# A change to a kernel

A Trainium2 kernel in raw Bass. Each change is traced through the code before it is run; then its result is given, and at the end why.

## The inputs

From the reference program:

~~~python
kernel_name = 'mk_adaln_d2_jaxref_r8_8c1278'
~~~

The reference program's inputs, by name, type and shape:

~~~text
L0_attn_x: float32 [8, 256, 128]
L0_attn_W_dkv: float32 [128, 32]
L0_attn_W_uk: float32 [32, 512]
L0_attn_W_uv: float32 [32, 512]
L0_attn_W_dq: float32 [128, 64]
L0_attn_W_uq: float32 [64, 512]
L0_attn_W_qr: float32 [64, 256]
L0_attn_W_kr: float32 [128, 32]
L0_attn_W_out: float32 [512, 128]
L0_attn_idx_wq: float32 [128, 256]
L0_attn_idx_wk: float32 [128, 64]
L0_attn_idx_w: float32 [4]
L0_attn_raw_delta: float32 [16]
L0_ffn_wqkv: float32 [2, 128, 1536]
L0_ffn_q_scale: float32 [2, 64]
L0_ffn_k_scale: float32 [2, 64]
L0_ffn_wo: float32 [2, 512, 128]
L0_ffn_ln_g: float32 [2, 128]
L0_ffn_ln_b: float32 [2, 128]
L0_ffn_w1: float32 [2, 128, 682]
L0_ffn_b1: float32 [2, 682]
L0_ffn_w2: float32 [2, 341, 128]
L0_ffn_b2: float32 [2, 128]
L0_c: float32 [8, 128]
L0_wmod: float32 [128, 768]
L1_attn_W_qkv: float32 [384, 128]
L1_attn_b_qkv: float32 [384]
L1_attn_W_out: float32 [128, 128]
L1_attn_b_out: float32 [128]
L1_ffn_gate_w: float32 [16, 128]
L1_ffn_expert_bias: float32 [16]
L1_ffn_w_gate: float32 [16, 128, 128]
L1_ffn_w_up: float32 [16, 128, 128]
L1_ffn_w_down: float32 [16, 128, 128]
L1_ffn_shared_gate_w: float32 [128, 128]
L1_ffn_shared_up_w: float32 [128, 128]
L1_ffn_shared_down_w: float32 [128, 128]
L1_c: float32 [8, 128]
L1_wmod: float32 [128, 768]
~~~

## The kernel

This version passes the check below. Parts that the changes do not touch are left out, as marked.

~~~python
import collections
import math
from contextlib import ExitStack
import numpy as np
import concourse.bass as bass
from concourse import mybir
F32 = mybir.dt.float32
BF16 = mybir.dt.bfloat16
U32 = mybir.dt.uint32
ALU = mybir.AluOpType
ACT = mybir.ActivationFunctionType
AX = mybir.AxisListType
P = 128
B, L, D = 8, 256, 128
NS = 2
ROUNDS = B // NS
NT = L // P
H, DH, DR, DC, DQ = 8, 64, 32, 32, 64
IH = 4
LW, RANKS = 64, 32
GT = L - LW
GP = 4
NG = GT // GP
GF = DC + 2 * DR
WIN = 64
HID = 341
HC = [128, 128, 85]
E1, TOPK = 16, 8
H1, D1, HR = 16, 8, 16
WMAX = 192
EXCLUDED, FORWARD, TAKEN = -3.0e38, -1.0e30, -3.4e38
MASKED = -1.0e30
SCALE_A = float(DH + DR) ** -0.5
SCALE_1 = 1.0 / math.sqrt(D1)
ROUTE = 2.826
PACKED = {"ident": (P,), "mask_i": (LW + RANKS + WMAX,), "source": (2,), "cT": (2, B), "w_kv": (DC + DR,),
# ... lines 37 to 39 left out
PACKED_LOADS = 2
LN_AND_EXP = "natural_log_exp_and_others"
LN_SHIFT = 65536.0
def shape_constants():
# ... lines 44 to 52 left out
    rank = np.arange(LW, LW + RANKS).astype(f)[None, :] * np.tile(theta, 2)[:, None]
# ... lines 54 to 65 left out
    sign = np.concatenate([-np.ones(DH // 2), np.ones(DH // 2)])
# ... lines 67 to 86 left out
LAYER = [("Q0", 3.5), ("Q1", 4.0), ("Q2", 3.5), ("Q3", 4.0), ("Q4", 2.5),
         ("W0", 2.5), ("W1", 3.3), ("W2", 3.3), ("W3", 3.5), ("W4", 3.0), ("W5", 2.0), ("M0", 2.2)]
SLOTS = ([("F0", 1.2), ("N0a", 1.2), ("N0b", 2.0), ("F1", 3.5), ("F2", 2.2), ("F3", 2.5), ("F4", 2.8), ("F5", 2.8),
# ... lines 90 to 99 left out
HALVED = {
# ... lines 101 to 107 left out
SPLIT = sorted(set(sum(HALVED.values(), [])))
SLOTS = [part for name, us in SLOTS for part in ([(name, us / 2), (name + "+", us / 2)] if name in SPLIT else [(name, us)])]
LAG = 45.0
def slot_order():
    where = [0.0, LAG]
    left = [[(name, us) for r in range(ROUNDS) for name, us in SLOTS] for s in range(NS)]
    gathered = 0
    order = []
    while any(left):
        ready = [s for s in range(NS) if left[s]]
        can = []
        for s in ready:
            name = left[s][0][0]
            turn = gathered % NS == s
            if name == "F9" and not turn:
                continue
            can.append(s)
        s = min(can, key=lambda i: where[i])
        name, us = left[s].pop(0)
        if name == "G7":
            gathered += 1
            where[1 - s] = where[1 - s] if left[1 - s] and left[1 - s][0][0] != "F9" else max(where[1 - s], where[s])
        where[s] += us
        order.append((s, name))
    return order
BUSY = ["1" * 400] * NS
def parts(engine, stream):
    whole = [name for name in SPLIT if name not in HALVED[engine]]
    for name in [name for name, _ in SLOTS * ROUNDS if name[-1] != "+" or name[:-1] not in whole]:
        if name in whole and name[0] != "X":
            yield name
            next(stream)
        else:
            assert next(stream) == name
            yield name
        if name in whole:
            yield name + "+"
GATHERED = ["gscore_mm", "gathT_mm"]
EXPERT_MM = ["e_gate", "e_gate", "e_up", "e_up"]
IN_ORDER = {
# ... lines 148 to 175 left out
GROUP = {name: group for group, names in IN_ORDER.items() for name in names}
ALONE = {"x_loaded": 16, "kv_split": 5, "q_ready": 2, "idx_saved": 32, "idx_part0": 16, "idx_part1": 16, "idx_part2": 16, "gsc_saved": 192, "gsc_back0": 64,
# ... lines 178 to 181 left out
    def __init__(self, sig, s):
        self.sig, self.s, self.r, self.sent = sig, s, 0, collections.Counter()
    def at(self, name, n, r=None):
        r = self.r if r is None else r
        if name in ALONE:
            return self.sig(f"{name}{self.s}"), ALONE[name] * r + n
        group = IN_ORDER[GROUP[name]]
        if n == 0:
            r, n = r - 1, group.count(name)
        places = [i + 1 for i, other in enumerate(group) if other == name]
        return self.sig(f"{GROUP[name]}{self.s}"), len(group) * r + places[n - 1]
    def one(self, name):
        if name in ALONE:
            return self.sig(f"{name}{self.s}"), 1
        group = IN_ORDER[GROUP[name]]
        assert group[self.sent[GROUP[name]] % len(group)] == name, name
        self.sent[GROUP[name]] += 1
        return self.sig(f"{GROUP[name]}{self.s}"), 1
class Steps:
    def __init__(self, eng, sem):
        self.eng, self.sem, self.n = eng, sem, 0
    def mark(self, ins):
        ins.then_inc(self.sem, 1)
        self.n += 1
        return self.n
    def wait(self, n=None):
        self.eng.wait_ge(self.sem, self.n if n is None else n)
    def link(self, ins):
        self.mark(ins)
        self.wait()
ARENA = 12320
class Views:
    def __init__(self, base):
        def part(first, n, rows=P):
            return base[0:rows, first:first + n]
        def three(first, a, n, rows=P):
            return part(first, a * n, rows).rearrange("p (a n) -> p a n", a=a)
        def four(first, a, c, n, rows=P):
            return part(first, a * c * n, rows).rearrange("p (a c n) -> p a c n", a=a, c=c)
        self.xT, self.fT, self.sh = (part(L * i, L) for i in range(3))
# ... lines 222 to 274 left out
def program(nc, A, out, idx_scratch, score_scratch):
    ctx = ExitStack()
    with ctx:
        def sb(name, shape, dt=F32):
            return ctx.enter_context(nc.sbuf_tensor(name, shape, dt))
        sems = {}
        def sig(name):
            if name not in sems:
                sems[name] = ctx.enter_context(nc.semaphore(name))
            return sems[name]
        late_loads = []
        def weight(name, shape, to):
            t = sb("w_" + name, shape)
            to.append((t[tuple(slice(None) for _ in shape)], A[name]))
            return t
        packed_loads, absorb_loads, table_loads = [], [], []
# ... lines 291 to 295 left out
        def packed(name):
            first = sum(width[n] for n in list(PACKED)[:list(PACKED).index(name)])
            view = all_packed[:, first:first + width[name]]
            axes = "abc"[:len(PACKED[name])]
            return view.rearrange(f"p ({' '.join(axes)}) -> p {' '.join(axes)}", **dict(zip(axes, PACKED[name])))
# ... lines 301 to 308 left out
        w_q2 = weight("w_q2", [DQ, H * DC + H * DR], absorb_loads)
# ... lines 310 to 337 left out
        hot = [hot_ring[:, 0, :], hot_ring[:, 1, :], idxb[:, 0:LW * RANKS], idxb[:, LW * RANKS:2 * LW * RANKS]]
        def staged(first, *widths):
            ends = np.cumsum([first, *widths]).tolist()
            return [arena[1][:, a:c] for a, c in zip(ends, ends[1:])]
        wmod, uqT, ukT, uvT, w_out0 = staged(768, 12 * D, 512, 256, 1024, 1024)
        (xpos, qk_scale, rope_cos, rope_sin, rope_t, mask_a, mask_w, rank_a, rank_b, rank_t, delta_row, w1o, delta_col, ang, dcol,
         c_act, c_den, mod_tmp, b1out) = staged(8736, 512, 512, 96, 96, 192, 320, 320, 32, 32, 32, 16, 128, 1, 128, 8, 16, 16, 64, 1)
        wmod = wmod.rearrange("p (l n) -> p l n", l=2)
        uqT, ukT, uvT, w_out0 = (t[0:DH].rearrange("p (h n) -> p h n", h=H) for t in (uqT, ukT, uvT, w_out0))
# ... lines 347 to 352 left out
        c_act, c_den = (t.rearrange("p (i n) -> p i n", i=2) for t in (c_act, c_den))
        mod_tmp = mod_tmp.rearrange("p (i j b) -> p i j b", i=2, j=4)
# ... lines 355 to 369 left out
        modT = sb("modT", [P, 12, B])
# ... lines 371 to 385 left out
        ps = ctx.enter_context(nc.psum_tensor("ps", [P, 8, 512], F32))
        def cols(k):
            return slice(P * k, P * k + P)
        def keys(T):
            return P if T == 0 else WMAX
        def key_cols(T):
            return slice(0, P) if T == 0 else slice(LW, L)
        def bc(ap, axis, n):
            v = ap.unsqueeze(axis)
            shape = list(v.shape)
            shape[axis] = n
            return v.broadcast_to(shape)
        def banks(s):
            return [ps[:, 4 * s + i, :] for i in range(4)]
        def before_in_gather(s, r):
            return (1 - s, r) if s else ((1 - s, r - 1) if r else None)
        block = ctx.enter_context(nc.Block())
        def sync_stream(sp, s):
# ... lines 404 to 406 left out
            for r in range(ROUNDS):
                b = NS * r + s
                of.r = r
                for name, _ in SLOTS:
# ... lines 411 to 428 left out
                    if name in ("G3", "G5", "G7"):
# ... lines 430 to 432 left out
                        for q in range(4):
                            sp.dma_start(to[q], m.gsc[32 * q:32 * q + 32, n, :]).then_inc(sig(f"gsc_saved{s}"), 16)
                    if name in ("G4", "G6", "A0"):
                        n = ("G4", "G6", "A0").index(name)
# ... lines 437 to 452 left out
        def _(sp):
            sp.dma_start(delta_row, A["raw_delta"].to_broadcast([P, DR // 2])).then_inc(sig("delta_loaded"), 16)
            sp.dma_start(delta_col, A["delta_col"]).then_inc(sig("delta_loaded"), 16)
            for dst, src in packed_loads:
                sp.dma_start(dst, src).then_inc(sig("packed_loaded"), 16)
            sp.dma_start(mem[0].x_tok, A["x"][0, :, :].rearrange("(t p) d -> p t d", p=P)).then_inc(sig("x_loaded0"), 16)
            sp.dma_start(wmod, A["wmod"]).then_inc(sig("wmod_loaded"), 16)
            for dst, src in absorb_loads:
                sp.dma_start(dst, src).then_inc(sig("absorb_loaded"), 16)
            sp.dma_start(mem[1].x_tok, A["x"][1, :, :].rearrange("(t p) d -> p t d", p=P)).then_inc(sig("x_loaded1"), 16)
            for dst, src in table_rows:
                n = dst.shape[-1] if len(dst.shape) == 2 else dst.shape[1] * dst.shape[2]
                flat = dst if len(dst.shape) == 2 else dst.rearrange("p a n -> p (a n)")
                sp.dma_start(flat, src.to_broadcast([P, n])).then_inc(sig("table_loaded"), 16)
            for dst, src in table_loads:
                sp.dma_start(dst, src).then_inc(sig("table_loaded"), 16)
            for dst, src in late_loads:
                sp.dma_start(dst, src).then_inc(sig("late_loaded"), 16)
            streams = [parts("sp", sync_stream(sp, s)) for s in range(NS)]
            for s, name in slot_order():
                assert next(streams[s]) == name
            for s in range(NS):
                sp.wait_ge(sig(f"y_stored{s}"), 16 * ROUNDS)
        def tensor_stream(pe, s):
# ... lines 477 to 480 left out
            busy = iter(BUSY[s])
            def keep_busy(to):
                for _ in range(int(next(busy), 36)):
                    mm(to, still[:, 0:P], still, start=True, stop=True)
            def ln_center(n, src):
                mm(bank[1][:, 0:L], center_mat[:, :], src, start=True, stop=True).then_inc(*one("ln_center"))
            def ln_var(n):
                keep_busy(bank[2][:, 0:L])
                pe.wait_ge(*at("ln_squared", n + 1))
                mm(bank[2][:, 0:L], mean_mat[:, :], m.sq, start=True, stop=True).then_inc(*one("ln_var"))
# ... lines 491 to 546 left out
            def turn_probs(g, u, probs, tail):
                T = u // 2
# ... lines 549 to 560 left out
            def values_wait(g, u):
                if u > 0:
                    pe.wait_ge(*at("u_out", 4 * g + u))
                if u >= 2:
                    pe.wait_ge(*at("u_pt_dve", 2 * g + u - 1))
                keep_busy(bank[3][:, 0:L])
                pe.wait_ge(*at("u_pt_act", 4 * g + u + 1))
            def att_values(u):
                T, PT = u // 2, m.PTa[u % 2]
                values_wait(0, u)
                for h in range(4):
                    lat = m.kvsrc[:, 0, 0:DC] if T == 0 else m.ckv_b
                    last = mm(bank[3][32 * h:32 * h + 32, 0:P], lat, PT[:, cols(h)], start=True, stop=(T == 0))
                if T == 1:
                    for h in range(4):
                        rows_ = slice(64 * (h % 2), 64 * (h % 2) + 64)
                        last = mm(bank[3][32 * h:32 * h + 32, 0:P], m.ckv_c[rows_, :], PT[rows_, 512 + P * (h // 2):640 + P * (h // 2)],
                                  start=False, stop=True)
                last.then_inc(*one("u_pv"))
            def turn_gathered():
                pe.wait_ge(*at("u_prob", 4))
                for h in range(H):
                    for T in range(2):
                        rows_, to, n = (slice(LW, P), 0, 16) if T == 0 else (slice(0, P), 16, 32)
                        for t in range(GP):
                            last = mm(bank[1][RANKS * t:RANKS * t + RANKS, NG * h + to:NG * h + to + n],
                                      m.probs_a[T][rows_, h, keys(T):], ident[rows_, rows_.start + t::GP], start=True, stop=True)
                last.then_inc(*one("xg_turned"))
            def win_scores(l, u):
                T, half = u // 2, u % 2
                n = keys(T)
                if u > 0:
                    pe.wait_ge(*at("u_bias", 4 * l + u + 4))
                for i in range(2):
                    for j in range(2):
                        rows_ = slice(DH * j, DH * j + DH)
                        last = mm(bank[j][:, n * i:n * i + n], m.qT[rows_, 2 * half + i, cols(T)],
                                  m.kT[rows_, 2 * half + i, key_cols(T)], start=True, stop=True)
                last.then_inc(*one("u_mm"))
            def win_probs(u):
                n = keys(u // 2)
                return m.probs_w[u % 3][:, 0:4 * n].rearrange("p (h n) -> p h n", h=4)[:, :, n - P:]
# ... lines 603 to 619 left out
            def layer_biases():
                for l in range(2):
                    for i in range(2):
                        for c in range(3):
                            n, c0, to = HC[c], HID * i + P * c, 6 * l + 3 * i + c
                            last = mm(bank[3][0:n, to:to + 1], w1[:, l, c0:c0 + n], ln_gb[:, l, 1:2], start=True, stop=True)
                last.then_inc(sig("b1_mm"), 1)
            def queries_keys(l, k):
                for j in range(2):
                    mm(bank[2 * k + j], m.sh[:, cols(k)], wqkv[:, l, 512 * j:512 * j + 512], start=True, stop=True)\
                        .then_inc(*one("qk_mm"))
            def values(l, c):
                mm(bank[c], m.sh[:, cols(c)], wqkv[:, l, 1024:], start=True, stop=True).then_inc(*one("v_mm"))
            def turn_queries(l, k, to):
                keep_busy(bank[to][:, 0:L])
                pe.wait_ge(*at("q_added", 2 * l + k + 1))
                for i in range(4):
                    last = pe.transpose(bank[to][:, cols(i)], m.own[k][:, cols(i)], ident[:, :])
                last.then_inc(*one("q_turn"))
            def turn_keys(l, k, to):
                keep_busy(bank[to][:, 0:L])
                pe.wait_ge(*at("k_ready", 2 * l + k + 1))
                for i in range(4):
                    last = pe.transpose(bank[to][:, cols(i)], m.own[k][:, 512 + P * i:640 + P * i], ident[:, :])
                last.then_inc(*one("k_turn"))
            def turn_q2(k):
                if k > 0:
                    pe.wait_ge(*at("qa_copied", k))
                    pe.wait_ge(*at("qb_copied", k))
                keep_busy(bank[0][:, 0:L])
                pe.wait_ge(*at("q_ready", k + 1))
                pe.wait_ge(*at("q_latent", k + 1))
                for i in range(4):
                    pe.transpose(bank[0][:, cols(i)], m.qa[k][:, 2 * i:2 * i + 2, :].rearrange("p h n -> p (h n)"), ident[:, :])
                for h in range(H):
                    last = pe.transpose(bank[1 + h // 4][0:GF, cols(h % 4)], m.qb[k][:, h, :], ident[:, :])
                last.then_inc(*one("q_turned"))
            def experts_of(i):
                return [0] if i == 0 else list(range(4 * i - 3, 4 * i + 1))
            def expert_gates(i):
                for j, e in enumerate(experts_of(i)):
                    last = mm(bank[j // 2][:, L * (j % 2):L * (j % 2) + L], experts[:, 0, e, :], m.hT, start=True, stop=True)
                    if j % 2 or i == 0:
                        last.then_inc(*one("e_gate"))
            def expert_ups(i):
                for j, e in enumerate(experts_of(i)):
                    to = bank[1] if i == 0 else bank[2 + j // 2]
                    last = mm(to[:, L * (j % 2):L * (j % 2) + L], experts[:, 1, e, :], m.hT, start=True, stop=True)
                    if j % 2 or i == 0:
                        last.then_inc(*one("e_up"))
# ... lines 670 to 672 left out
                else:
                    pe.wait_ge(*at("e_silu", 2 * i + 1))
                    keep_busy(bank[0][:, 0:L])
                pe.wait_ge(*at("e_hidden", 1 if i == 0 else 2 * i + 1))
                for j, e in enumerate(experts_of(i)):
                    for k in range(NT):
                        last = mm(bank[2 + j // 2][:, 256 * (j % 2) + P * k:256 * (j % 2) + P * k + P],
                                  m.moe_h[:, L * j + P * k:L * j + P * k + P], experts[:, 2, e, :], start=True, stop=True)
                    if j % 2 or i == 0:
                        last.then_inc(*one("e_down"))
            for r in range(ROUNDS):
                of.r = r
                b = NS * r + s
                pe.wait_ge(*at("x_loaded", 16))
                if (r, s) == (0, 1):
                    pe.wait_ge(sig("absorbed"), 1)
                if r > 0:
                    pe.wait_ge(*at("e_silu", 0))
                for k in range(NT):
                    last = pe.transpose(bank[0][:, cols(k)], m.x_tok[:, k, :], ident[:, :])
                last.then_inc(*one("x_turned"))
                yield "F0"
                keep_busy(bank[1][:, 0:L])
                pe.wait_ge(*at("xT_copied", 1))
                ln_center(0, m.xT)
                yield "N0a"
                if r > 0:
                    pe.wait_ge(*at("e_sum", 0))
                ln_var(0)
                yield "N0b"
                keep_busy(bank[0][:, 0:L])
                pe.wait_ge(*at("ln_out", 1))
                mm(bank[0][:, 0:L], w_ki[:, :], m.hT, start=True, stop=True)
                mm(bank[0][:, L:], w_qi[:, 0:P], m.hT, start=True, stop=True).then_inc(*one("a_proj"))
                for k in range(NT):
                    mm(bank[2][:, 128 * k:128 * k + 64], m.hT[:, cols(k)], w_kv[:, :], start=True, stop=True)
                mm(bank[2][:, 192:224], m.hT[:, LW:LW + P], w_kv[:, 0:DC], start=True, stop=True)
                for j in range(2):
                    rows_ = slice(LW * j, LW * j + LW)
                    mm(bank[2][rows_, 64:128], m.hT[:, P:P + LW], w_kv[:, :], start=True, stop=True)
                    last = mm(bank[2][rows_, 224:256], m.hT[:, L - LW:], w_kv[:, 0:DC], start=True, stop=True)
                last.then_inc(*one("kv_proj"))
                yield "F1"
                if r > 0:
                    pe.wait_ge(*at("e_tmp", 0))
                mm(bank[3][:, 0:L], w_qi[:, P:], m.hT, start=True, stop=True)
                mm(bank[3][0:DQ, L:], w_dq[:, :], m.hT, start=True, stop=True).then_inc(*one("a_proj"))
                yield "F1+"
                keep_busy(bank[1][:, 0:L])
                pe.wait_ge(*at("a_copied", 2))
# ... lines 723 to 729 left out
                last.then_inc(*one("iscore_mm"))
                yield "F2"
                pe.wait_ge(*at("a_copied", 3))
                if (r, s) == (0, 0):
                    pe.wait_ge(sig("absorbed"), 1)
                mm(bank[3], m.cqT[:, cols(0)], w_q2[:, :], start=True, stop=True).then_inc(*one("q2_mm"))
                yield "F3"
                pe.wait_ge(*at("ka_ready", 1))
                for k in range(NT):
# ... lines 739 to 741 left out
                pe.wait_ge(*at("q_latent", 1))
                mm(bank[3], m.cqT[:, cols(1)], w_q2[:, :], start=True, stop=True).then_inc(*one("q2_mm"))
                yield "F4"
                yield "F5"
                yield "F6"
# ... lines 747 to 809 left out
                for l in range(2):
                    if r == 0 and l == 0:
                        pe.wait_ge(sig("late_loaded"), 16 * len(late_loads))
                    if l == 0:
                        keep_busy(bank[0][:, 0:L])
# ... lines 815 to 910 left out
                for v in range(4):
                    G, T = v // 2, v % 2
# ... lines 913 to 932 left out
                def values1(G):
                    pe.wait_ge(*at("st_exp", 8 * G + 8))
                    for c in range(2):
                        for j in range(2):
                            for e in range(4):
                                last = mm(bank[0][32 * e:32 * e + 32, 0:L],
                                          m.v_own[:, c, j, P * G + 32 * e:P * G + 32 * e + 32], m.PT1[2 * G + c][:, e, j, :],
                                          start=(c == 0 and j == 0), stop=(c == 1 and j == 1))
                    last.then_inc(*one("x_pv"))
# ... lines 942 to 981 left out
                for k in range(NT):
                    pe.transpose(bank[3][:, P + P * k:P + P * k + P], m.xT[:, cols(k)], ident[:, :])
                mm(bank[3][:, 3 * P:], bc(modT[:, 11, b], 1, P), ident[:, :], start=True, stop=True).then_inc(*one("route_mm"))
                expert_gates(0)
                expert_ups(0)
# ... lines 987 to 992 left out
                        if i == 1:
                            pe.wait_ge(*at("e_hidden", 1))
                        else:
                            pe.wait_ge(*at("e_silu", 2 * i - 1))
                        expert_gates(i)
                        yield f"E{i}"
                        pe.wait_ge(*at("e_sum", i))
                        if i > 1:
                            pe.wait_ge(*at("e_tmp", i - 1))
                        expert_ups(i)
                    yield f"E{i}" + ("+" if i < 5 else "")
                yield "E6"
        @block.tensor
        def _(pe):
            mm = pe.matmul
            def absorb():
                pe.wait_ge(sig("wmod_loaded"), 16)
                pe.wait_ge(sig("c_act_ready"), 1)
                for j in range(12):
                    last = mm(ps[:, 4, B * j:B * j + B], wmod[:, j // 6, D * (j % 6):D * (j % 6) + D], c_act[:, j // 6, :],
                              start=True, stop=True)
                last.then_inc(sig("mod_mm"), 1)
                pe.wait_ge(sig("absorb_loaded"), 16 * len(absorb_loads))
                for h in range(H):
                    mm(ps[0:DQ, 5, DC * h:DC * h + DC], uqT[:, h, :], ukT[:, h, :], start=True, stop=True)
                for h in range(H):
                    mm(ps[:, 6 + h // 4, D * (h % 4):D * (h % 4) + D], uvT[:, h, :], w_out0[:, h, :], start=True, stop=True)
                mm(ps[:, 5, 256:257], w1o, b1v[:, :], start=True, stop=True).then_inc(sig("absorb_mm"), 1)
            pe.wait_ge(sig("packed_loaded"), 16 * PACKED_LOADS)
            pe.wait_ge(sig("centered"), 1)
            streams = [parts("pe", tensor_stream(pe, s)) for s in range(NS)]
            order = slot_order()
            for i, (s, name) in enumerate(order):
                if i == order.index((0, "N0b")):
                    absorb()
                assert next(streams[s]) == name
        tables = [LN_AND_EXP]
        def table(act, name):
            if tables[0] != name:
                if name == LN_AND_EXP:
                    act.preload_act_table_set(name)
                else:
                    act.preload_act_table(name)
                tables[0] = name
        def scalar_stream(act, st, s):
            m, bank = mem[s], banks(s)
            of = Signals(sig, s)
            at, one = of.at, of.one
            def copy(dst, src):
                return act.activation(dst, src, ACT.Copy)
            def ln_square(n):
                act.wait_ge(*at("ln_center", n + 1))
                act.activation(m.sq, bank[1][:, 0:L], ACT.Square).then_inc(*one("ln_squared"))
            def ln_rstd(n):
                table(act, LN_AND_EXP)
                act.wait_ge(*at("ln_var", n + 1))
                st.link(act.activation(m.rstd, bank[2][:, 0:L], ACT.Ln, bias=eps_col[:, :]))
                act.activation(m.rstd, m.rstd, ACT.Exp, scale=-0.5).then_inc(*one("ln_rstd"))
            def split_copy(i, src, n):
                if n > 0:
                    act.wait_ge(*at("kv_split", n))
                copy(m.kv_part[i], src).then_inc(*one("kv_split"))
            def query_parts(k):
                q_abs, q_mu = m.q_tmp[k][0:2]
                raw = bank[3][:, H * DC:]
                table(act, LN_AND_EXP)
                act.wait_ge(*at("q2_mm", k + 1))
# ... lines 1060 to 1065 left out
                lat = bank[3][:, 0:256].rearrange("p (h n) -> p h n", h=H)
                copy(m.qa[k][:, :, 0:DC], lat)
                copy(m.qb[k][:, :, 0:DC], lat).then_inc(*one("q_latent"))
            def queries_out(k):
                act.wait_ge(*at("q_turned", k + 1))
                copy(m.qaT[:, :, cols(k)], bank[0].rearrange("p (i n) -> p i n", i=4)).then_inc(*one("qa_copied"))
                t0, t1, p0 = (0, LW, LW) if k == 0 else (LW, GT, 0)
                for i in range(2):
                    src = bank[1 + i][0:GF, :].rearrange("p (h t) -> p t h", h=4)[:, p0:P, :]
                    ins = copy(m.qbT[:, t0:t1, 4 * i:4 * i + 4], src)
                ins.then_inc(*one("qb_copied"))
            def gathered_out(n):
                act.wait_ge(*at("gscore_mm", n + 1))
                copy(m.gsc[:, n, :], bank[2]).then_inc(*one("gsc_ready"))
                act.wait_ge(*at("gathT_mm", n + 1))
                copy(m.gathT[:, 16 * n:16 * n + 16, :], bank[3].rearrange("p (j c) -> p j c", c=DC)).then_inc(*one("gathT_ready"))
            def turned_out(g, u, dst):
                act.wait_ge(*at("u_turned", 6 * g + (1, 2, 3, 5)[u]))
                if u >= 2:
                    act.wait_ge(*at("u_pv", 4 * g + u - 1))
                copy(dst[:, 0:512], bank[2]).then_inc(*one("u_pt_act"))
            def key_squares(l, k):
                act.wait_ge(*at("qk_mm", 4 * l + 2 * k + 2))
                act.activation(m.squares[k][:, 512:], bank[2 * k + 1], ACT.Square).then_inc(*one("qk_squared"))
            def query_squares(l, k):
                act.wait_ge(*at("qk_parts", 4 * l + 2 * k + 1))
                act.activation(m.squares[k][:, 0:512], bank[2 * k], ACT.Square).then_inc(*one("qk_squared"))
            def values_out(l, c):
                act.wait_ge(*at("v_mm", 2 * l + c + 1))
                copy(m.v[:, c, :], bank[c]).then_inc(*one("v_copied"))
            def middle_values_out():
                even = bank[0][LW:P, :].rearrange("p (i j n) -> p i j n", j=2, n=DH)[:, :, 0, :]
                copy(m.v_mid, even).then_inc(*one("v_copied"))
            def rescale(l, k):
                table(act, LN_AND_EXP)
                act.wait_ge(*at("ssq_ready", 2 * l + k + 1))
                st.link(act.activation(rs[s][:, k, :], ssq[s][:, k, :], ACT.Ln, scale=LN_SHIFT))
                act.activation(rs[s][:, k, :], rs[s][:, k, :], ACT.Exp, scale=-0.5, bias=shift_col[:, :]).then_inc(*one("rs_ready"))
            def queries_turned(l, k, at_):
                act.wait_ge(*at("q_turn", 2 * l + k + 1))
                copy(m.qT[:, :, cols(k)], bank[at_].rearrange("p (i n) -> p i n", i=4)).then_inc(*one("q_copied"))
            def keys_turned(l, k, at_):
                act.wait_ge(*at("k_turn", 2 * l + k + 1))
                copy(m.kT[:, :, cols(k)], bank[at_].rearrange("p (i n) -> p i n", i=4)).then_inc(*one("k_copied"))
            for r in range(ROUNDS):
# ... lines 1111 to 1126 left out
                copy(m.qi[:, 512:768], bank[3][:, 0:L]).then_inc(*one("a_copied"))
                copy(m.cqT, bank[3][0:DQ, L:]).then_inc(*one("a_copied"))
                act.wait_ge(*at("kr_abs", 1))
                st.link(act.activation(m.kr_abs, m.kr_abs, ACT.Exp, scale=-1.0))
# ... lines 1131 to 1337 left out
        def _(act):
            st = Steps(act, sig("act_step"))
            act.wait_ge(sig("delta_loaded"), 32)
            act.activation(ang[:, 0, :], delta_row, ACT.Exp, scale=-1.0).then_inc(sig("delta_exp"), 1)
            act.activation(dcol[:, 0:1], delta_col, ACT.Exp, scale=-1.0).then_inc(sig("delta_exp"), 1)
            act.wait_ge(sig("packed_loaded"), 16 * PACKED_LOADS)
            act.activation(c_den[:, :, :], cT[:, :, :], ACT.Exp, scale=-1.0).then_inc(sig("c_exp"), 1)
            act.wait_ge(sig("delta_ready"), 2)
            for t in (ang, dcol[:, :].unsqueeze(2)):
                for i in range(2):
                    act.activation(t[:, 5 + i, :], t[:, 3 + i, :], ACT.Sin).then_inc(sig("delta_sin"), 1)
            act.preload_act_table_set(LN_AND_EXP)
            act.wait_ge(sig("cols_set"), 4)
            streams = [parts("act", scalar_stream(act, st, s)) for s in range(NS)]
            order = slot_order()
            for i, (s, name) in enumerate(order):
                if i == order.index((0, "F1")):
                    act.wait_ge(sig("absorbed"), 1)
                    for j in range(4):
                        part = slice(32 * j, 32 * j + 32)
                        ins = act.activation(w_vo4[part, :, :], w_vo[part, j::4, :], ACT.Copy)
                    ins.then_inc(sig("w_vo4_set"), 1)
                assert next(streams[s]) == name
        def vector_stream(dve, st, s):
            m, bank = mem[s], banks(s)
            of = Signals(sig, s)
            at, one = of.at, of.one
            def ln_scaled(n, dst, scale, bias):
                dve.wait_ge(*at("ln_rstd", n + 1))
                st.link(dve.tensor_tensor(dst, bank[1][:, 0:L], m.rstd, ALU.mult))
                dve.tensor_scalar(dst, dst, scale, bias, ALU.mult, ALU.add).then_inc(*one("ln_out"))
            def modulated(n, dst, c):
                ln_scaled(n, dst, modT[:, c, b:b + 1], modT[:, c - 1, b:b + 1])
            def shift():
                dve.tensor_copy(m.sh[0:64, :], m.fT[0:64, :]).then_inc(*one("shifted"))
                dve.tensor_copy(m.sh[64:P, 1:L], m.fT[64:P, 0:L - 1]).then_inc(*one("shifted"))
            def normed(g, u, probs, tail):
                dve.wait_ge(*at("u_exp", 4 * g + u + 1))
                st.link(dve.reciprocal(rl[s][:, u, :], ls[s][:, u, :]))
                first = 0 if g == 0 or u < 2 else WMAX - P
                part = probs[:, :, first:first + P]
                ins = dve.tensor_tensor(part, part, bc(rl[s][:, u, :], 2, P), ALU.mult)
                if u >= 2:
                    rest = probs[:, :, P:WMAX] if g == 0 else probs[:, :, 0:first]
                    ins = dve.tensor_tensor(tail.rearrange("p (h n) -> p h n", h=4), rest,
                                            bc(rl[s][:, u, :], 2, WMAX - P), ALU.mult)
# ... lines 1384 to 1387 left out
            def maxima(u, n, masked, mask, least):
                for h in range(4):
                    ins = dve.tensor_tensor_reduce(masked[:, h, 0:n], bank[h % 2][:, n * (h // 2):n * (h // 2) + n], mask,
                                                   1.0, least(h), ALU.add, ALU.max, mx[s][:, u, h:h + 1])
                st.link(ins)
            def turned_out(g, u, dst):
                dve.wait_ge(*at("u_turned", 6 * g + (0, 0, 4, 6)[u]))
                dve.wait_ge(*at("u_pv", 4 * g + u - 1))
                dve.tensor_copy(dst[:, 512:768], bank[3][:, 256:512]).then_inc(*one("u_pt_dve"))
# ... lines 1397 to 1410 left out
            def square_sums(l, k):
                dve.wait_ge(*at("qk_squared", 4 * l + 2 * k + 2))
                st.link(dve.tensor_reduce(ssq[s][:, k, :], m.squares[k].rearrange("p (h n) -> p h n", n=DH), AX.X, ALU.add))
                dve.tensor_scalar(ssq[s][:, k, :], ssq[s][:, k, :], 1e-24, None, ALU.max).then_inc(*one("ssq_ready"))
            def expert_sum(g):
                if g == 0:
# ... lines 1417 to 1432 left out
            for r in range(ROUNDS):
# ... lines 1434 to 1520 left out
                def normed_a(u):
                    T, half = u // 2, u % 2
                    normed(0, u, m.probs_a[T][:, 4 * half:4 * half + 4, :], m.tail_a[half])
# ... lines 1524 to 1638 left out
                for v in range(4):
                    G, T = v // 2, v % 2
# ... lines 1641 to 1650 left out
                    to = m.mneg[:, T, G, :].rearrange("p (h n) -> p h n", n=HR)[:, :, D1]
                    dve.tensor_scalar(to, mx1[s][:, T, 8 * G:8 * G + 8], -1.0, None, ALU.mult).then_inc(*one("x_neg"))
                    yield f"X{v + 1}+"
                dve.wait_ge(*at("m_turned", 1))
# ... lines 1655 to 1665 left out
                dve.wait_ge(*at("x_out", 1))
                dve.scalar_tensor_tensor(m.xT, bank[2][:, 0:L], modT[:, 8, b:b + 1], m.xT, ALU.mult, ALU.add)\
                   .then_inc(*one("x_updated"))
                yield "X13"
# ... lines 1670 to 1677 left out
                for k in range(NT):
                    st.mark(dve.max(rsm[s][:, 8 * k:8 * k + 8], sel[:, k, :]))
                st.wait()
                for k in range(NT):
                    st.mark(dve.match_replace(rep[:, k, :], rsm[s][:, 8 * k:8 * k + 8], sel[:, k, :], TAKEN))
                st.wait()
                st.link(dve.tensor_tensor(rep, rep, sel, ALU.not_equal))
# ... lines 1685 to 1706 left out
        def _(dve):
# ... lines 1708 to 1712 left out
            for s in range(NS):
                st.mark(dve.memset(mem[s].sh, 0.0))
            dve.wait_ge(sig("delta_exp"), 2)
            for t in (ang[:, 0:5, :], dcol[:, 0:5].unsqueeze(2)):
                st.link(dve.tensor_scalar(t[:, 1, :], t[:, 0, :], 1.0, None, ALU.add))
                st.link(dve.reciprocal(t[:, 2, :], t[:, 1, :]))
                st.link(dve.tensor_scalar(t[:, 3, :], t[:, 2, :], -2.0 * math.pi, math.pi, ALU.mult, ALU.add))
                dve.tensor_scalar(t[:, 4, :], t[:, 3, :], 0.5, None, ALU.mult).then_inc(sig("delta_ready"), 1)
            dve.wait_ge(sig("packed_loaded"), 16 * PACKED_LOADS)
            dve.wait_ge(sig("cols_set"), 4)
            dve.tensor_tensor(center_mat[:, :], ident, mean_mat[:, :], ALU.subtract).then_inc(sig("centered"), 1)
            dve.wait_ge(sig("c_exp"), 1)
            st.link(dve.tensor_scalar(c_den[:, :, :], c_den[:, :, :], 1.0, None, ALU.add))
            st.link(dve.reciprocal(c_act[:, :, :], c_den[:, :, :]))
            dve.tensor_tensor(c_act[:, :, :], c_act[:, :, :], cT[:, :, :], ALU.mult).then_inc(sig("c_act_ready"), 1)
            dve.wait_ge(sig("mod_mm"), 1)
            st.link(dve.tensor_copy(modT[:, :, :], ps[:, 4, 0:12 * B].rearrange("p (j b) -> p j b", b=B)))
            st.mark(dve.tensor_scalar(modT[:, 1::3, :], modT[:, 1::3, :], 1.0, None, ALU.add))
            gate, sign, size = modT[:, 2::3, :], mod_tmp[:, 0], mod_tmp[:, 1]
            st.mark(dve.tensor_scalar(sign, gate, 0.0, None, ALU.is_ge))
            st.link(dve.scalar_tensor_tensor(size, gate, -1.0, gate, ALU.mult, ALU.max))
            st.link(dve.tensor_scalar(size, size, 0.25, None, ALU.max))
            st.link(dve.tensor_scalar(sign, sign, 2.0, -1.0, ALU.mult, ALU.add))
            st.link(dve.tensor_tensor(gate, sign, size, ALU.mult))
            def absorbed():
                dve.wait_ge(sig("absorb_mm"), 1)
                dve.tensor_copy(w_q2[:, 0:H * DC], ps[0:DQ, 5, 0:H * DC])
                for i in range(2):
                    dve.tensor_copy(w_vo[:, 4 * i:4 * i + 4, :], ps[:, 6 + i, :].rearrange("p (h n) -> p h n", h=4))
                st.link(dve.tensor_tensor(b1out, ps[:, 5, 256:257], b1o[:, :], ALU.add))
                dve.tensor_scalar(b1mod[:, :], modT[:, 8, :], b1out, None, ALU.mult).then_inc(sig("absorbed"), 1)
            def rope_tables():
                dve.wait_ge(sig("table_loaded"), 16 * (len(table_loads) + len(table_rows)))
                dve.wait_ge(sig("delta_sin"), 4)
                for t in (ang, dcol[:, :].unsqueeze(2)):
                    st.link(dve.tensor_scalar(t[:, 5, :], t[:, 5, :], -1.0, None, ALU.mult))
                    st.link(dve.tensor_tensor(t[:, 7, :], t[:, 6, :], t[:, 6, :], ALU.mult))
                    st.link(dve.tensor_scalar(t[:, 6, :], t[:, 7, :], 2.0, -1.0, ALU.mult, ALU.add))
                sd, cd = bc(ang[:, 5, :], 1, 6), bc(ang[:, 6, :], 1, 6)
                hd = DR // 2
                st.mark(dve.tensor_tensor(rope_t[:, 0, :, :], rope_cos[:, :, :], cd, ALU.mult))
                st.link(dve.tensor_tensor(rope_t[:, 1, :, :], rope_sin[:, :, :], sd, ALU.mult))
                st.link(dve.tensor_tensor(ropeC[:, :, 0:hd], rope_t[:, 0, :, :], rope_t[:, 1, :, :], ALU.subtract))
                st.mark(dve.tensor_copy(ropeC[:, :, hd:DR], ropeC[:, :, 0:hd]))
                st.mark(dve.tensor_tensor(rope_t[:, 0, :, :], rope_sin[:, :, :], cd, ALU.mult))
                st.link(dve.tensor_tensor(rope_t[:, 1, :, :], rope_cos[:, :, :], sd, ALU.mult))
                st.link(dve.tensor_tensor(ropeS[:, :, hd:DR], rope_t[:, 0, :, :], rope_t[:, 1, :, :], ALU.add))
                st.mark(dve.tensor_scalar(ropeS[:, 0:4, 0:hd], ropeS[:, 0:4, hd:DR], -1.0, None, ALU.mult))
                dve.tensor_copy(ropeS[:, 4:6, 0:hd], ropeS[:, 4:6, hd:DR]).then_inc(sig("tables_set"), 1)
                st.wait()
                dve.wait_ge(sig("tables_set"), 1)
            def other_tables():
                st.link(dve.tensor_scalar(rank_t, rank_a, dcol[:, 6:7], None, ALU.mult))
                st.link(dve.scalar_tensor_tensor(rank_tab[:, :], rank_b, dcol[:, 5:6], rank_t, ALU.mult, ALU.add))
                st.mark(dve.memset(rank_tab[0:DC, :], 1.0))
                st.mark(dve.tensor_copy(mask_a_bf[:, :], mask_a))
                st.mark(dve.tensor_copy(mask_w_bf[:, :], mask_w))
                for l in range(2):
                    for T in range(2):
                        ins = dve.tensor_tensor(xtab[:, l, T, :], xpos[:, T, :], qk_scale[:, l, :], ALU.mult)
                ins.then_inc(sig("tables_set"), 1)
                st.wait()
                dve.wait_ge(sig("tables_set"), 2)
            streams = [parts("dve", vector_stream(dve, st, s)) for s in range(NS)]
            order = slot_order()
            for i, (s, name) in enumerate(order):
                if i == order.index((0, "F1")):
                    absorbed()
                if i == order.index((0, "F2")):
                    rope_tables()
                if i == order.index((0, "F8")):
                    other_tables()
                assert next(streams[s]) == name
        def pool_stream(pool, st, s):
            m = mem[s]
            of = Signals(sig, s)
            at, one = of.at, of.one
            def rope(k):
                q_abs, q_mu, q_c, q_s = m.q_tmp[k]
                v8 = lambda ap: ap.rearrange("p (h n) -> p h n", h=H)
                pool.wait_ge(*at("q2_log", k + 1))
                st.link(pool.tensor_tensor(q_mu, q_mu, q_abs, ALU.add))
                for i, dsts in ((0, (m.qa[k][:, :, DC:],)), (1, (m.qb[k][:, :, DC:2 * DC], m.qb[k][:, :, 2 * DC:]))):
                    C, Sn = ropeC[:, 2 * i + k, :], ropeS[:, 2 * i + k, :]
                    pool.tensor_tensor(v8(q_c), v8(q_mu), bc(C, 1, H), ALU.mult)
# ... lines 1798 to 1804 left out
            def added(l, k):
                for j in range(2):
                    own, turned = m.own[k][:, 512 * j:512 * j + 512], m.turned[k][:, 512 * j:512 * j + 512]
                    pool.wait_ge(*at("qk_parts", 4 * l + 2 * k + j + 1))
                    ins = pool.tensor_tensor(own, own, turned, ALU.add)
                    if j == 0:
                        ins.then_inc(*one("q_added"))
                    else:
                        st.mark(ins)
            def refined(l, k):
                pool.wait_ge(*at("rs_ready", 2 * l + k + 1))
                nt, g = newton[s], rs[s][:, k, :]
                st.link(pool.tensor_tensor(nt, ssq[s][:, k, :], g, ALU.mult))
                st.link(pool.tensor_tensor(nt, nt, g, ALU.mult))
                st.link(pool.tensor_scalar(nt, nt, -0.5, 1.5, ALU.mult, ALU.add))
                st.link(pool.tensor_tensor(g, g, nt, ALU.mult))
            def normed_keys(l, k):
                own = m.own[k][:, 512:].rearrange("p (h n) -> p h n", h=H)
                pool.tensor_tensor(own, own, bc(rs[s][:, k, H:], 2, DH), ALU.mult).then_inc(*one("k_ready"))
                pool.tensor_scalar(cqs[s][:, k, :], rs[s][:, k, 0:H], 8.0, None, ALU.mult).then_inc(*one("rs_final"))
            for r in range(ROUNDS):
                of.r = r
                for name in ("F0", "N0a", "N0b", "F1", "F2", "F3"):
                    yield name
                rope(0)
                yield "F4"
                pool.wait_ge(*at("kv_split", 1))
                pool.tensor_tensor(m.kv_rem[0], m.kvsrc[:, 0:2, :], m.kv_part[0], ALU.subtract).then_inc(*one("kv_split"))
# ... lines 1833 to 1892 left out
                for g in range(1, 5):
# ... lines 1894 to 1896 left out
                    first = m.y2 if g > 1 else m.tmp[:, 0, :, :]
                    pool.tensor_tensor(m.y2, first, m.tmp[:, 1, :, :], ALU.add).then_inc(*one("e_pool"))
                    if g < 4:
                        pool.wait_ge(*at("e_pool", g))
# ... lines 1901 to 1909 left out
        def _(pool):
            st = Steps(pool, sig("pool_step"))
            pool.wait_ge(sig("tables_set"), 1)
            streams = [parts("pool", pool_stream(pool, st, s)) for s in range(NS)]
            for s, name in slot_order():
                assert next(streams[s]) == name
def lay_out(a):
# ... lines 1917 to 1928 left out
    o["uvT"] = np.tile(n["L0_attn_W_uv"].reshape(DC, H, DH).transpose(2, 1, 0), (1, 1, 4))
# ... lines 1930 to 1933 left out
    o["delta_col"] = np.tile(n["L0_attn_raw_delta"], GF // (DR // 2)).reshape(GF, 1)
# ... lines 1935 to 1967 left out
    both = [np.concatenate([n[f"L1_ffn_shared_{name}_w"][None], n["L1_ffn_w_" + name]], 0)
            for name in ("gate", "up", "down")]
# ... lines 1970 to 1972 left out
def kernel(**inputs):
# ... lines 1974 to 1977 left out
    A = {k: nc.dram_tensor("in_" + k, v.shape, mybir.dt.from_np(v.dtype), kind="ExternalInput").ap()
         for k, v in arrays.items()}
    out = nc.dram_tensor("out_x", (B, L, D), F32, kind="ExternalOutput").ap()
    idx = nc.dram_tensor("idx_scratch", (NS, GT * RANKS), BF16, kind="Internal").ap()
    scores = nc.dram_tensor("score_scratch", (NS, 3, P * 512), F32, kind="Internal").ap()
# ... lines 1983 to 1986 left out
~~~

## The check

Each version is built for the chip and then run in the instruction-level simulator with its race detector on. The run must end, and the outputs must be finite and agree with the reference within bounds. A version can fail by a data race, a semaphore race, a deadlock, NaN or inf, wrong values, a read of memory that it has not written, or a refusal by the build. The simulator fills memory that was never written with NaN and refuses most reads of bytes that still belong to an earlier tile.

## Change 1, to the kernel above

~~~diff
--- before.py
+++ after.py
@@ -685,7 +685,8 @@
                 b = NS * r + s
                 pe.wait_ge(*at("x_loaded", 16))
                 if (r, s) == (0, 1):
-                    pe.wait_ge(sig("absorbed"), 1)
+                    pe.wait_ge(sig("absorbed"), 2)
+                    pe.wait_ge(sig("mod_set"), 2)
                 if r > 0:
                     pe.wait_ge(*at("e_silu", 0))
                 for k in range(NT):
@@ -1005,16 +1006,20 @@
         @block.tensor
         def _(pe):
             mm = pe.matmul
-            def absorb():
+            def modulation(first, end):
                 pe.wait_ge(sig("wmod_loaded"), 16)
                 pe.wait_ge(sig("c_act_ready"), 1)
-                for j in range(12):
+                for j in range(first, end):
                     last = mm(ps[:, 4, B * j:B * j + B], wmod[:, j // 6, D * (j % 6):D * (j % 6) + D], c_act[:, j // 6, :],
                               start=True, stop=True)
                 last.then_inc(sig("mod_mm"), 1)
+            def absorb_queries():
                 pe.wait_ge(sig("absorb_loaded"), 16 * len(absorb_loads))
                 for h in range(H):
-                    mm(ps[0:DQ, 5, DC * h:DC * h + DC], uqT[:, h, :], ukT[:, h, :], start=True, stop=True)
+                    last = mm(ps[0:DQ, 5, DC * h:DC * h + DC], uqT[:, h, :], ukT[:, h, :], start=True, stop=True)
+                last.then_inc(sig("absorb_mm"), 1)
+            def absorb_values():
+                pe.wait_ge(sig("absorb_loaded"), 16 * len(absorb_loads))
                 for h in range(H):
                     mm(ps[:, 6 + h // 4, D * (h % 4):D * (h % 4) + D], uvT[:, h, :], w_out0[:, h, :], start=True, stop=True)
                 mm(ps[:, 5, 256:257], w1o, b1v[:, :], start=True, stop=True).then_inc(sig("absorb_mm"), 1)
@@ -1024,7 +1029,13 @@
             order = slot_order()
             for i, (s, name) in enumerate(order):
                 if i == order.index((0, "N0b")):
-                    absorb()
+                    modulation(0, 2)
+                if i == order.index((0, "F1")):
+                    modulation(2, 12)
+                if i == order.index((0, "F2")):
+                    absorb_queries()
+                if i == order.index((0, "F3")):
+                    absorb_values()
                 assert next(streams[s]) == name
         tables = [LN_AND_EXP]
         def table(act, name):
@@ -1351,8 +1362,8 @@
             streams = [parts("act", scalar_stream(act, st, s)) for s in range(NS)]
             order = slot_order()
             for i, (s, name) in enumerate(order):
-                if i == order.index((0, "F1")):
-                    act.wait_ge(sig("absorbed"), 1)
+                if i == order.index((0, "F4")):
+                    act.wait_ge(sig("absorbed"), 2)
                     for j in range(4):
                         part = slice(32 * j, 32 * j + 32)
                         ins = act.activation(w_vo4[part, :, :], w_vo[part, j::4, :], ACT.Copy)
@@ -1725,18 +1736,28 @@
             st.link(dve.tensor_scalar(c_den[:, :, :], c_den[:, :, :], 1.0, None, ALU.add))
             st.link(dve.reciprocal(c_act[:, :, :], c_den[:, :, :]))
             dve.tensor_tensor(c_act[:, :, :], c_act[:, :, :], cT[:, :, :], ALU.mult).then_inc(sig("c_act_ready"), 1)
-            dve.wait_ge(sig("mod_mm"), 1)
-            st.link(dve.tensor_copy(modT[:, :, :], ps[:, 4, 0:12 * B].rearrange("p (j b) -> p j b", b=B)))
-            st.mark(dve.tensor_scalar(modT[:, 1::3, :], modT[:, 1::3, :], 1.0, None, ALU.add))
-            gate, sign, size = modT[:, 2::3, :], mod_tmp[:, 0], mod_tmp[:, 1]
-            st.mark(dve.tensor_scalar(sign, gate, 0.0, None, ALU.is_ge))
-            st.link(dve.scalar_tensor_tensor(size, gate, -1.0, gate, ALU.mult, ALU.max))
-            st.link(dve.tensor_scalar(size, size, 0.25, None, ALU.max))
-            st.link(dve.tensor_scalar(sign, sign, 2.0, -1.0, ALU.mult, ALU.add))
-            st.link(dve.tensor_tensor(gate, sign, size, ALU.mult))
-            def absorbed():
+            raw_mod = ps[:, 4, 0:12 * B].rearrange("p (j b) -> p j b", b=B)
+            def first_modulation():
+                dve.wait_ge(sig("mod_mm"), 1)
+                dve.tensor_copy(modT[:, 0, :], raw_mod[:, 0, :])
+                dve.tensor_scalar(modT[:, 1, :], raw_mod[:, 1, :], 1.0, None, ALU.add).then_inc(sig("mod_set"), 1)
+                dve.wait_ge(sig("mod_set"), 1)
+            def other_modulations():
+                dve.wait_ge(sig("mod_mm"), 2)
+                st.link(dve.tensor_copy(modT[:, 2:, :], raw_mod[:, 2:, :]))
+                st.mark(dve.tensor_scalar(modT[:, 4::3, :], modT[:, 4::3, :], 1.0, None, ALU.add))
+                gate, sign, size = modT[:, 2::3, :], mod_tmp[:, 0], mod_tmp[:, 1]
+                st.mark(dve.tensor_scalar(sign, gate, 0.0, None, ALU.is_ge))
+                st.link(dve.scalar_tensor_tensor(size, gate, -1.0, gate, ALU.mult, ALU.max))
+                st.link(dve.tensor_scalar(size, size, 0.25, None, ALU.max))
+                st.link(dve.tensor_scalar(sign, sign, 2.0, -1.0, ALU.mult, ALU.add))
+                dve.tensor_tensor(gate, sign, size, ALU.mult).then_inc(sig("mod_set"), 1)
+                dve.wait_ge(sig("mod_set"), 2)
+            def absorbed_queries():
                 dve.wait_ge(sig("absorb_mm"), 1)
-                dve.tensor_copy(w_q2[:, 0:H * DC], ps[0:DQ, 5, 0:H * DC])
+                dve.tensor_copy(w_q2[:, 0:H * DC], ps[0:DQ, 5, 0:H * DC]).then_inc(sig("absorbed"), 1)
+            def absorbed_values():
+                dve.wait_ge(sig("absorb_mm"), 2)
                 for i in range(2):
                     dve.tensor_copy(w_vo[:, 4 * i:4 * i + 4, :], ps[:, 6 + i, :].rearrange("p (h n) -> p h n", h=4))
                 st.link(dve.tensor_tensor(b1out, ps[:, 5, 256:257], b1o[:, :], ALU.add))
@@ -1776,10 +1797,15 @@
             streams = [parts("dve", vector_stream(dve, st, s)) for s in range(NS)]
             order = slot_order()
             for i, (s, name) in enumerate(order):
+                if i == order.index((0, "N0b")):
+                    first_modulation()
                 if i == order.index((0, "F1")):
-                    absorbed()
+                    other_modulations()
+                    rope_tables()
                 if i == order.index((0, "F2")):
-                    rope_tables()
+                    absorbed_queries()
+                if i == order.index((0, "F3")):
+                    absorbed_values()
                 if i == order.index((0, "F8")):
                     other_tables()
                 assert next(streams[s]) == name
~~~

### Trace

1. The hunks in order.
 - PE stream, (r, s) = (0, 1): the wait on `absorbed` becomes 2, and a wait `mod_set` 2 is added.
 - PE `absorb()` is split: `modulation(first, end)` writes bank 4 and increments `mod_mm` per call. `absorb_queries` writes bank 5 columns 0:256 on partitions 0:64 and increments `absorb_mm`. `absorb_values` writes banks 6 and 7 and bank 5 column 256, and increments `absorb_mm`.
 - PE order: `modulation(0, 2)` before N0b, `modulation(2, 12)` before F1, queries before F2, values before F3.
 - ACT: the `w_vo4` copies move from F1 to F4 and wait for `absorbed` 2.
 - DVE preamble: the modT work is split into `first_modulation` and `other_modulations`, with new semaphore `mod_set`. `absorbed` is split in two, writing `w_q2`, then `w_vo`, `b1out`, `b1mod`.
 - DVE order: first before N0b; others plus `rope_tables` before F1; queries before F2; values before F3.

2. Slot order. `where = [0.0, LAG]` with LAG 45, so stream 0 is taken until its time passes 45. F0 1.2, N0a 1.2, N0b 2.0, F1 3.5, F2 2.2 and F3 2.5 total 12.6. All preamble pieces therefore precede stream 1's F0 on every engine. Stream 1 owns banks 4 to 7, and stream 0 owns banks 0 to 3.

3. Semaphore counts. `mod_mm` goes to 1 after j = 0, 1 and to 2 after j = 2..11. DVE waits 1, then 2. `absorb_mm` goes to 1 and 2, both from PE; DVE waits 1, then 2. `absorbed` goes to 1 at the `w_q2` copy and to 2 at `b1mod`, both from DVE. `mod_set` goes to 1 and 2, both from DVE. Each semaphore has one incrementing engine, and each value names one instruction. No wait can be met by a different increment.

4. Can the waits form a cycle? PE `modulation(0, 2)` needs `wmod_loaded` and `c_act_ready`, both from the DMA or the DVE preamble ahead of any slot. Previously DVE waited for `mod_mm` before any slot; now it waits just before N0b. PE F3 waits for `absorbed` 1. DVE gives it before its F2, needing `absorb_mm` 1, which PE issues before its own F2. DVE's wait for `absorb_mm` 2 stands before its F3, and PE gives that before its F3 wait. ACT waits for `absorbed` 2 before F4, after all its F3 work. `rope_tables` waits for DMA loads and `delta_sin`, which come from ACT's preamble. The DVE slot bodies are left out, but these printed edges all point backwards in slot order.

5. Is modT written before it is read? `first_modulation` writes chunks 0 and 1. `modulated` takes scale `modT[:, c]` and bias `modT[:, c - 1]`, so the first norm with c = 1 needs exactly those two. The increment is on the second DVE op. Is the first covered? VectorE is strict FIFO, and the Trainium skill's VectorE page says that the next op does not start until the pipe empties but that this is not a visibility fence. Here the wait on the second op's completion follows, and that op is also one intervening DVE op, which that page lists as removing the stale read. In `other_modulations`, the copy of chunks 2 to 11 is linked. `4::3` gives chunks 4, 7, 10 and `2::3` gives 2, 5, 8, 11, which are disjoint. The marks are covered by the next `st.link`. `b1mod` reads chunk 8 later, after `mod_set` 2. PE's first read of chunk 11 is in the route step, far behind.

6. `w_q2`: the DMA fills it whole, and PE waits for `absorb_loaded` before the matmuls that lead to DVE's overwrite of columns 0:256. PE's F3 wait on `absorbed` 1 covers the read. `w_vo` is copied before `b1mod` increments `absorbed` to 2, and ACT waits for that 2. Closed.

7. Bank 4. DVE reads it in `dve.tensor_copy(modT[:, 0, :], raw_mod[:, 0, :])` and in the `tensor_scalar` from `raw_mod[:, 1, :]`, which are columns 0:8 and 8:16, all partitions. What does PE do meanwhile? After `modulation(0, 2)` raises `mod_mm` to 1, PE runs its N0b slot: one `keep_busy` matmul into bank 2, a wait for `ln_squared` 1, and the `ln_var` matmul. It then enters `modulation(2, 12)`, whose waits are `wmod_loaded` 16 and `c_act_ready` 1. Both are already met. It writes `ps[:, 4, 16:96]`.

8. Does anything order DVE's two reads before those writes? `ln_squared` comes from ACT's `ln_square`, which waits only for `ln_center` from PE's N0a slot, before `modulation(0, 2)`. `mod_set` 1 is waited on only by DVE. PE's wait for `ln_out` 1 is inside slot F1, after `modulation(2, 12)`. No path leads from the DVE reads to the PE writes. The bytes are disjoint (0:16 against 16:96), but bank and all four quadrants are the same. The Trainium skill's PSUM page says that a TensorE write and a VectorE read on one bank and quadrant collide even at disjoint columns, and that the guard must be by bank. The old code made all twelve matmuls before one increment, so DVE's read came after every bank-4 write.

9. Bank 5, same question. `absorb_queries` raises `absorb_mm` to 1, and DVE reads `ps[0:DQ, 5, 0:256]`. PE runs F2 (the wait for `a_copied` 2, with part of the slot left out), then `absorb_values` waits only for `absorb_loaded` and writes `ps[:, 5, 256:257]`. PE's wait for `absorbed` 1 is inside F3, after that write. DVE may be late, since `rope_tables` with its table loads now sits ahead of `absorbed_queries`. The printed lines show no order here; a left-out F2 line might supply one.

10. Does the kernel elsewhere guard by bank? `values_wait` takes `u_pt_dve` before `keep_busy(bank[3][:, 0:L])` and `u_pt_act` only after it. DVE's `turned_out` reads bank 3 columns 256:512, so the former wait keeps a write to columns 0:256 off that bank during the read. That is bank-level ordering.

11. How close are the bank-4 accesses in time? DVE's two small ops start once `mod_mm` is 1, while PE has two 256-column matmuls first. The reads may well end earlier, so a detector that looks only at real overlap could miss this one. Nothing enforces that gap.

12. Stream 1's first use of banks 4 to 7 waits for `absorbed` 2 and `mod_set` 2, after all DVE reads. Closed.

13. Weighing: counts, modT order and the moved ACT copies hold. The missing order is bank 4 between `first_modulation`'s reads and `modulation(2, 12)`, present on every schedule as an unordered pair; bank 5 is second. The forecast is a PSUM bank race. The remaining doubt is whether disjoint columns that probably do not overlap in time are reported.

Verdict before the run: it fails with a data race (chance of passing: 27 in 100).

### Result

The version failed with a data race.

~~~text
PsumBankConflict: PSUM bank conflict (core 0): DVE READ(ps) and the earlier PE WRITE(ps) both use PSUM bank 4, partitions 0-31, and nothing orders them: the earlier instruction is PE instruction #16 and engine DVE is only synchronized with PE instructions through #6.
Prior Instruction I-447 :  PE Matmult out=[dt.float32@ps_set+2120:[[4096, 128], [1, 8]]] in=[dt.float32@arena1_set+11169:[[12320, 128], [1, 8]], dt.float32@arena1_set+1920:[[12320, 128], [1, 128]]] start_tensor_calc=True stop_tensor_calc=True tile_size=(128, 128) tile_position=(0, 0) 
Current Instruction I-12077 : DVE TensorCopy wait:S[mod_mm]>=1 out=[dt.float32@modT_set:[[96, 128], [1, 8]]] in=[dt.float32@ps_set+2048:[[4096, 128], [1, 8]]] 
~~~

## Trying a fix

Steps 7 and 8 found it. `ps_set+2120` is column 72 of bank 4, so PE #16 is the j = 9 matmul of `modulation(2, 12)`. DVE's read at `ps_set+2048` waits only for `mod_mm` 1. PE must wait for `mod_set` 1 first; step 9's bank 5 pair likewise needs `absorbed` 1.

~~~diff
--- before.py
+++ after.py
@@ -1032,8 +1032,10 @@
                     modulation(0, 2)
                 if i == order.index((0, "F1")):
+                    pe.wait_ge(sig("mod_set"), 1)
                     modulation(2, 12)
                 if i == order.index((0, "F2")):
                     absorb_queries()
                 if i == order.index((0, "F3")):
+                    pe.wait_ge(sig("absorbed"), 1)
                     absorb_values()
                 assert next(streams[s]) == name
~~~

Both DVE reads of bank 4 precede `mod_set` 1, and the bank 5 copy carries `absorbed` 1, so each later PE write follows its read. No cycle appears in print: DVE gives `mod_set` 1 before N0b after PE's first two matmuls, and `absorbed` 1 before F2 after `absorb_queries`. No count changes. The remaining risk is a left-out reader of `b1mod` or a table that relied on the old order. Chance of passing: 88 in 100.

The patched version passed the check.

The run confirms that the waits suffice together; the patched version was not run on a chip. It cures bank 4. The bank 5 wait was not tested alone, so its need is unproven. It also delays the writes to banks 6 and 7 until after `rope_tables`, and `modulation(2, 12)` can no longer overlap DVE's first reads. The forecast's "PE's first two matmuls" are the first two of `modulation`; other PE work comes earlier.

## Why change 1 failed

The deciding rule is the Trainium skill's PSUM page: a TensorE write and a VectorE read of one bank and quadrant must be ordered even when their columns are disjoint. Before the change, all twelve matmuls came before the single `mod_mm` increment, so that wait covered the whole bank. On a chip the pair can collide if the accesses coincide, with error 1004 and mostly wrong read data. The timing was not run there.

The trace in hindsight. The forecast was right. Steps 7 and 8 decided it, and they hold. The doubt of steps 11 and 13 is settled: the check reported the disjoint columns because it asks for order. It names the matmul as the earlier access, so step 11's guess that the reads may end first is not borne out by this run. Step 9's bank 5 pair was not reported. It rested partly on left-out F2 lines, and whether it fails alone is not run; the patched version orders it with `pe.wait_ge(sig("absorbed"), 1)` before `absorb_values()`. Step 5 took c = 1 for the first norm, whose call is left out.

To carry over. When a batch of matmuls into one PSUM bank is split so that another engine reads the first part early, check that every later matmul into the same bank and quadrant is ordered after that read, by a wait of its own or by one that already stands before it. Otherwise one of the two parts can go to another bank or quadrant, and its order against the other users there must be checked in the same way, or the reader can wait for the whole batch, as it did before the change.
